# A change to a kernel

A Trainium2 kernel in raw Bass. Each change is traced through the code before it is run; then its result is given, and at the end why.

## The inputs

The reference program's inputs, by name, type and shape:

~~~text
x: float32 [12500, 128]
src: int32 [412500]
dst: int32 [412500]
edge_attr_50: float32 [412500, 50]
edge_weight: float32 [412500]
L0_gnn_W1: float32 [128, 128]
L0_gnn_b1: float32 [128]
L0_gnn_W2: float32 [128, 128]
L0_gnn_b2: float32 [128]
L1_gnn_lin1_w: float32 [128, 128]
L1_gnn_nn_w1: float32 [128, 50]
L1_gnn_nn_b1: float32 [128]
L1_gnn_nn_w2: float32 [128, 128]
L1_gnn_nn_b2: float32 [128]
L1_gnn_lin2_w: float32 [128, 128]
L1_gnn_lin2_b: float32 [128]
~~~

## The kernel

This version passes the check below. Parts that the changes do not touch are left out, as marked.

~~~python
from contextlib import ExitStack
import concourse.bass as bass
from concourse import mybir
D = 128
P = 128
N = 12500
E = 412500
GAUSS = 50
UNIT = 512
G = UNIT // P
UNITS = -(-N // UNIT)
NPAD = UNITS * UNIT
SUB = 8
HALF = SUB // 2
HE = HALF * P
TE = SUB * P
T = -(-E // TE)
EPAD = T * TE
NGRP = -(-T // P)
WIN = 42
KEEP = 3 * WIN
MAXJOBS = T * (-(-N // WIN))
LN_EPS = 1e-5
CREDIT = 4
# ... lines 25 to 30 left out
PARTS = 4
PT = -(-T // PARTS)
PART_COLS = PT * SUB
TURN = 3
SLOTS = TURN * PT
PART_ROWS = SLOTS * BLOCK
TABLES = 2
# ... lines 38 to 44 stand in the diff
PAIRS = NB + SUB
PLAN_STEPS = 9
assert SUMMING % 2 == 0 and TABLE_TILES % 2 == 0
assert PT * TE // BLOCK + NB < SLOTS and NB < PT
def edge_network_kernel(nc, x_rows, x_cols, src_cols, dst_cols, w_cols, dst_rows,
                        attr_cols, W1, b1, W2, b2, lin1T, nn1T, nn2T, nnb2, lin2T, lin2b, out):
    f32, i32, i16, bf16 = mybir.dt.float32, mybir.dt.int32, mybir.dt.int16, mybir.dt.bfloat16
# ... lines 52 to 54 left out
    ds = bass.ds
    ctx = ExitStack()
    with ctx:
        def sb(name, shape, dt):
            return ctx.enter_context(nc.sbuf_tensor(name, shape, dt))
        def sem(name):
            return ctx.enter_context(nc.semaphore(name))
# ... lines 62 to 73 stand in the diff
        meta = sb("meta", [P, T * SUB, 2], f32)
        base = sb("base", [P, T + 1], i32)
        basef = sb("basef", [P, T], f32)
        nwin = sb("nwin", [P, T + 1], i32)
        ident = sb("ident", [P, P], f32)
        lower = sb("lower", [P, P], bf16)
        ones16 = sb("ones16", [P, P], bf16)
# ... lines 81 to 89 left out
        pidx = sb("pidx", [P, 1], f32)
        spare_rows = sb("spare_rows", [P, SUB], f32)
        half_pi = sb("half_pi", [P, 1], f32)
        eps = sb("eps", [P, 1], f32)
        ones3 = sb("ones3", [P, P], bf16)
        bias3 = {n: sb(f"bias3_{n}", [P, HE], bf16) for n in ("b2", "nnb2", "lin2b")}
        zero = sb("zero", [P, 4 * RW], f32)
        zero16 = sb("zero16", [P, P], bf16)
        ends = sb("ends", [P, PARTS * PT], i32)
        tail = sb("tail", [P, 1], i32)
        slot_node = sb("slot_node", [P, PARTS * SLOTS + TURN], i32)
        slot_row = sb("slot_row", [P, PARTS * SLOTS + TURN], i32)
        w_sb = {n: sb(f"w_{n}", [P, D], f32) for n in ("W1", "W2", "lin1T", "nn2T", "lin2T")}
        nn1 = sb("nn1", [P, D], f32)
        b1c = sb("b1c", [P, 1], f32)
        bank = [ctx.enter_context(nc.psum_tensor(f"bank{i}", [P, 512], f32)) for i in range(8)]
        aggT = sb("aggT", [D, NPAD + P], f32)
        x_loaded = sem("x_loaded")
        gathered = [sem(f"gathered{s}") for s in range(SUB)]
        landed = [[sem(f"landed{k}_{h}") for h in range(2)] for k in range(2)]
        with ExitStack() as c0:
# ... lines 111 to 122 left out
            src_cols_in, dst_cols_in, w_in = sem("src_cols_in"), sem("dst_cols_in"), sem("w_in")
# ... lines 124 to 127 left out
            s_dv, parted, bucketed, turns_done, env_steps = (
                sem(n) for n in ("window_steps", "src_parted", "bucketed", "turns_done", "envelope_steps"))
            g = [min(P, T - P * i) for i in range(NGRP)]
            COLS = T * SUB
            bucket_i = aggT[:, 0:COLS].bitcast(i32)
            place_i = aggT[:, COLS:2 * COLS].bitcast(i32)
# ... lines 134 to 136 left out
            with nc.Block() as block:
                @block.sync
                def _(sp):
                    for i in range(NGRP):
                        sp.dma_start(rows_i[0:g[i], i, :], dst_rows[P * i:P * i + g[i], :]).then_inc(dst_in[i], 16)
                    sp.dma_start(wgt[:, :], w_cols).then_inc(w_in, 16)
# ... lines 143 to 146 left out
                    sp.dma_start(base[:, 0:T], base_d[0:T, :].rearrange("t o -> o t").broadcast_to([P, T])).then_inc(s_tab, 16)
                    sp.dma_start(nwin[:, 0:T], nwin_d[0:T, :].rearrange("t o -> o t").broadcast_to([P, T])).then_inc(s_tab, 16)
                    for i in range(NGRP):
                        sp.wait_ge(dst_half, i + 1)
                        sp.dma_start(dst16[P * i:P * i + g[i], :], rows_h[0:g[i], i, :]).then_inc(s_st, 16)
                    sp.wait_ge(s_st, 16 * NGRP)
# ... lines 153 to 159 stand in the diff
                    act.dma_start(nn1[0:GAUSS + 1, :], nn1T).then_inc(nn1_in, 16)
                    act.dma_start(dst_i, dst_cols).then_inc(dst_cols_in, 16)
                    for i in range(NGRP):
                        act.wait_ge(dst_in[i], 16)
                        nc.scalar.activation(rows_h[0:g[i], i, :], rows_i[0:g[i], i, :], ACT.Copy).then_inc(dst_half, 1)
                    act.wait_ge(dst_cols_in, 16)
                    nc.scalar.activation(dstf[:, :], dst_i, ACT.Copy)
                    act.wait_ge(parted, 1)
                    nc.scalar.activation(bucket16[:, :], bucket_i, ACT.Copy).then_inc(bucketed, 1)
                    act.wait_ge(parted, 2)
# ... lines 170 to 179 left out
                def _(pool):
# ... lines 181 to 222 left out
                    for i, n in enumerate(("b2", "nnb2", "lin2b")):
                        for k in range(3):
                            pool.dma_start(bias3[n][k:k + 1, :], bpart[0:1, k, i, :, :].rearrange("o a d -> o (a d)")).then_inc(s_b3, 16)
                    pool.wait_ge(s_b3, 16 * 9)
                    for s in range(SUB):
                        pool.wait_ge(gathered[s], 16)
                @block.vector
                def _(dve):
# ... lines 231 to 236 stand in the diff
                    hi, mid, lo = (bpart[0:1, k, :, 0, :] for k in range(3))
                    dve.tensor_copy(hi, brow[:, :, :]).then_inc(s_split, 1)
# ... lines 239 to 245 left out
                    dve.tensor_copy(bpart[:, :, :, 1:4, :].rearrange("o k i a d -> o (k i) a d"),
                                    bpart[:, :, :, 0:1, :].rearrange("o k i a d -> o (k i) a d")
                                    .broadcast_to([1, 9, 3, D])).then_inc(s_split, 1)
# ... lines 249 to 255 left out
                    dve.tensor_scalar(span_f[:, :], most[:, :], (WIN - 1) / 2, 1.0 / WIN, ALU.subtract, ALU.mult).then_inc(s_dv, 1)
                    dve.wait_ge(s_dv, 2 * NGRP + 2)
                    dve.tensor_single_scalar(span_f[:, :], span_f[:, :], MAGIC, ALU.add).then_inc(s_dv, 1)
# ... lines 259 to 266 stand in the diff
                    dve.tensor_scalar(turned, turned, MAGIC, -2 * CUTOFF, ALU.subtract, ALU.mult).then_inc(turns_done, 1)
                    dve.wait_ge(turns_done, 2)
                    dve.tensor_tensor(turned, wgt[:, :], turned, ALU.add).then_inc(turns_done, 1)
                    dve.wait_ge(s_pool, 18)
                    for k in range(3):
                        dve.tensor_scalar(past[:, k:k + 1], pidx[:, :], float(WIN * (k + 1)), -float(WIN) if k < 2 else -float(2 * NPAD),
                                          ALU.is_ge, ALU.mult).then_inc(past_set, 1)
                    for k in range(3):
                        dve.wait_ge(past_set, 3 + k)
                        dve.tensor_tensor(pidx[:, :], pidx[:, :], past[:, k:k + 1], ALU.add).then_inc(past_set, 1)
# ... lines 277 to 282 left out
        with ExitStack() as c1:
            def sb1(name, shape, dt):
                return c1.enter_context(nc.sbuf_tensor(name, shape, dt))
            with ExitStack() as c2:
                def sb2(name, shape, dt):
                    return c2.enter_context(nc.sbuf_tensor(name, shape, dt))
                gidx = [sb2(f"gidx{h}", [P, HALF], i32) for h in range(2)]
# ... lines 290 to 296 left out
                attr = sb2("attr", [P, 2, HE], f32)
                soft1 = [sb2(f"soft1_{h}", [P, HE], f32) for h in range(2)]
                hid = sb2("hid", [P, 2, HE], f32)
                cnt_i, blocks_i = sb2("bucket_rows_i", [P, 1], i32), sb2("bucket_blocks_i", [P, 1], i32)
                blocks, next_row = sb2("bucket_blocks", [P, P], f32), sb2("next_row", [P, 1], f32)
                at_or_past, used = sb2("at_or_past", [P, SLOTS], bf16), sb2("used_rows", [P, SLOTS], f32)
                turns_f = sb2("turns_f", [P, 2], f32)
                weights_in = sem("weights_in")
                gidx_ready = [sem(f"gidx_ready{h}") for h in range(2)]
                summed, onehot_ready, fixed_set = sem("summed"), sem("onehot_ready"), sem("fixed_set")
                flushed, rel_set, passed, passed_sp = sem("flushed"), sem("rel_set"), sem("passed_pool"), sem("passed_sp")
# ... lines 308 to 314 left out
                attr_padded, attr_in = sem("attr_padded"), sem("attr_in")
                z1_set, abs1, exp1, ln1, hid_set = (sem(n) for n in ("z1_set", "abs1", "exp1", "ln1", "hid_set"))
                hid_st = sem("hid_stored")
                blocks_cleared = sem("blocks_cleared")
                parts = [(q, q * PT, min((q + 1) * PT, T)) for q in range(PARTS)]
                def made(k, h):
                    return 2 * k + h + 1
                def taken_up(k, h):
                    return 2 * k + h + 3
                with nc.Block() as block:
                    @block.sync
                    def _(sp):
                        sp.dma_start(aggT[:, 0:NPAD], x_cols).then_inc(x_loaded, 16)
                        for n, v in (("W1", W1), ("W2", W2), ("lin1T", lin1T), ("nn2T", nn2T), ("lin2T", lin2T)):
                            sp.dma_start(w_sb[n][:, :], v).then_inc(weights_in, 16)
                        sp.dma_start(b1c[:, :], b1).then_inc(weights_in, 16)
                        def store_hidden(t):
# ... lines 332 to 360 stand in the diff
                            nc.scalar.activation(soft1[h][:, :], bank[2 + h][:, :], ACT.Abs).then_inc(abs1, 1)
                            act.wait_ge(abs1, made(t, h))
                            nc.scalar.activation(soft1[h][:, :], soft1[h][:, :], ACT.Exp, scale=-1.0).then_inc(exp1, 1)
                            act.wait_ge(exp1, made(t, h))
# ... lines 365 to 383 stand in the diff
                    def _(pool):
                        jobs = TileTable(pool, "pool0", nwin)
                        with pool.Fori(0, T) as t:
                            windows = jobs.windows()
                            with pool.Fori(0, windows):
                                j = jobs.number()
                                for s in range(SUB):
# ... lines 391 to 397 stand in the diff
                                        bass.IndirectOffsetOnAxis(ap=gidx[s // HALF][:, s % HALF:s % HALF + 1], axis=0),
                                    ).then_inc(gathered[s], 16)
                                jobs.step()
                    @block.tensor
                    def _(pe):
# ... lines 403 to 411 left out
                        nc.tensor.matmul(bank[0][:, 0:WIN], lower[:, :], zero16[:, 0:WIN], start=True, stop=True).then_inc(summed, SUB)
                        for h in range(2):
                            nc.tensor.matmul(bank[2 + h][:, :], ident[:, :], zero[:, 0:HE], start=True, stop=True).then_inc(z1_set, 1)
                        pe.sem_inc(counted, 1)
                        jobs = TileTable(pe, "pe0", nwin)
                        for q, first, past_last in parts:
                            plan_part(q)
                            with pe.Fori(first, past_last) as t:
                                windows = jobs.windows()
# ... lines 421 to 424 left out
                                for s in range(SUB):
                                    ins = nc.tensor.matmul(in_tile, ones16[:, :], oha[:, s, :], start=(s == 0), stop=(s == SUB - 1))
# ... lines 427 to 444 left out
                    def _(dve):
# ... lines 446 to 458 left out
                        def hidden(t, h):
# ... lines 460 to 462 left out
                        def plan_part(q):
# ... lines 464 to 483 left out
                            at = slice(q * SLOTS, (q + 1) * SLOTS)
# ... lines 485 to 496 left out
                        for q, first, past_last in parts:
                            plan_part(q)
                            with dve.Fori(first, past_last) as t:
# ... lines 500 to 505 left out
                                windows = jobs.windows()
                                with dve.Fori(0, windows):
                                    j = jobs.number()
                                    node = jobs.first_node()
# ... lines 510 to 512 left out
                                    for s in range(SUB):
                                        ins = dve.tensor_scalar(onehot[:, s, :], cols[:, 0:WIN], rel[:, s:s + 1], wgt[:, ds(here + s, 1)],
# ... lines 515 to 538 left out
                                if q + 1 < PARTS:
                                    dve.wait_ge(bucket_counts, NB + t)
                                    count_bucket(dve, counts, bucket16, cols, hits, q + 1, t - first).then_inc(bucket_counts, 1)
# ... lines 542 to 553 left out
                        dve.tensor_single_scalar(tail[:, :], turns_f[:, 1:2], MAGIC, ALU.subtract)
            layer0_nodes(nc, sem, sb1, aggT, x_rows, x1_d, h1_parts, w_sb, b1c, bias3, ones3, ident, eps, zero, spare, bank, landed)
# ... lines 556 to 562 stand in the diff
def done(c, h):
# ... lines 564 to 569 stand in the diff
class TileTable:
    def __init__(self, engine, name, nwin, base=None):
        self.engine, self.nwin, self.base = engine, nwin, base
        self.job, self.count, self.next_count, self.node, self.next_node = (
            engine.alloc_register(f"{name}_{r}") for r in ("job", "count", "next_count", "node", "next_node"))
        engine.reg_mov(self.job, 0)
# ... lines 576 to 578 left out
    def windows(self):
        self.engine.reg_mov(self.count, self.next_count)
        if self.base is not None:
            self.engine.reg_mov(self.node, self.next_node)
        return self.engine.snap(self.count, min_val=1, max_val=-(-N // WIN))
    def number(self):
        return self.engine.snap(self.job, min_val=0, max_val=MAXJOBS)
    def first_node(self):
        return self.engine.snap(self.node, min_val=0, max_val=NPAD - WIN)
    def read_ahead(self, t):
        self.engine.reg_load(self.next_count, self.nwin[0:1, bass.ds(t + 1, 1)])
        if self.base is not None:
            self.engine.reg_load(self.next_node, self.base[0:1, bass.ds(t + 1, 1)])
    def step(self):
        self.engine.reg_add(self.job, self.job, 1)
        if self.base is not None:
            self.engine.reg_add(self.node, self.node, WIN)
class RowTable:
    def __init__(self, engine, name):
        self.engine = engine
        self.sent = [engine.alloc_register(f"{name}_sent{b}") for b in range(2)]
        for b in range(2):
            engine.reg_mov(self.sent[b], 0)
    def number(self, b):
        return self.engine.snap(self.sent[b], min_val=0, max_val=MAXJOBS)
    def step(self, b):
        self.engine.reg_add(self.sent[b], self.sent[b], 1)
# ... lines 606 to 619 stand in the diff
                             mybir.AluOpType.is_equal, mybir.AluOpType.add, accum_out=counts[:, bass.ds(b, 1)])
def prime(engine, spare, semaphore, zero):
    engine.dma_start(spare, zero[0:1, 0:16]).then_inc(semaphore, 16)
def wait_apart(engine, semaphore, value, passed):
    engine.wait_ge(semaphore, value)
    engine.sem_inc(passed, 1)
# ... lines 626 to 674 left out
def layer0_nodes(nc, sem, sbuf, aggT, x_rows, x1_d, h1_parts, w_sb, b1c, bias3, ones3, ident, eps, zero, spare, bank, landed):
    f32, bf16, i32 = mybir.dt.float32, mybir.dt.bfloat16, mybir.dt.int32
# ... lines 677 to 684 left out
    hid, std_set, x1T_set, h1_set, high_set, mid_set = (sem(f"n_{n}") for n in ("hid", "std", "x1T", "h1", "high", "mid"))
# ... lines 686 to 690 left out
    with nc.Block() as block:
        @block.sync
        def _(sp):
# ... lines 694 to 713 left out
        def _(pe):
# ... lines 715 to 727 left out
            def turn(c, h):
# ... lines 729 to 731 left out
                for g in range(G):
                    ins = nc.tensor.transpose(bank[4 + k][:, g * P:g * P + P], x1[k][:, g, :], ident[:, :])
                ins.then_inc(turned, 1)
            def linear(c, h):
# ... lines 736 to 738 left out
                for g in range(G):
                    ins = nc.tensor.matmul(bank[6 + k][:, g * P:g * P + P], x1T[k][:, g * P:g * P + P], w_sb["lin1T"][:, :],
# ... lines 741 to 747 left out
        def _(act):
# ... lines 749 to 763 left out
            def take_h1(c, h):
                k = h % 2
                act.wait_ge(lin, done(c, h))
                act.wait_ge(rest_set, freed(c, h))
                nc.scalar.activation(h1[k][:, :, :], bank[6 + k][:, :].rearrange("p (g d) -> p g d", g=G),
                                     ACT.Copy).then_inc(h1_set, 1)
                act.wait_ge(parts_stored[k], 16 * (turns(c, h) + 1))
                act.wait_ge(h1_set, done(c, h))
                nc.scalar.activation(parts[k][:, :, 0, :], h1[k][:, :, :], ACT.Copy).then_inc(high_set, 1)
                act.wait_ge(rest_set, done(c, h))
                nc.scalar.activation(parts[k][:, :, 2, :], rest[k][:, :, :], ACT.Copy).then_inc(mid_set, 1)
# ... lines 775 to 783 left out
        def _(pool):
# ... lines 785 to 792 left out
        def _(dve):
# ... lines 794 to 800 left out
            def norm(c, h):
                k = h % 2
                dve.wait_ge(std_set, done(c, h))
                dve.wait_ge(x1_stored[k], 16 * (turns(c, h) + 1))
                wait_apart(dve, turned, freed(c, h), passed)
                layer_norm_rows(dve, steps, passed, c, h, y[k], mean_var[k], std[k], rstd[k], x1[k])
            def second_part(c, h):
                k = h % 2
                dve.wait_ge(high_set, done(c, h))
                dve.wait_ge(parts_set, freed(c, h))
                dve.tensor_tensor(rest[k][:, :, :], h1[k][:, :, :], parts[k][:, :, 0, :], ALU.subtract).then_inc(rest_set, 1)
            def third_part(c, h):
                k = h % 2
                dve.wait_ge(mid_set, done(c, h))
                dve.wait_ge(rest_set, done(c, h))
                dve.tensor_tensor(parts[k][:, :, 1, :], rest[k][:, :, :], parts[k][:, :, 2, :], ALU.subtract).then_inc(parts_set, 1)
            for s in (rest_set, parts_set):
                dve.sem_inc(s, CREDIT)
# ... lines 819 to 843 stand in the diff
    hot_set, summed1, added = (sem(n) for n in ("hot_set", "summed1", "added"))
    alone = PT + BEHIND
    most_pairs = (PARTS * PT - SUMMING) // 2
    pairs = SUMMING // 2
    def room(sent):
        return 16 * HALF * (sent + 1)
# ... lines 850 to 855 left out
    with nc.Block() as block:
        @block.sync
        def _(sp):
# ... lines 859 to 892 stand in the diff
                    wait_apart(sp, summed1, first_slot(c, k), passed_sp)
                sp.dma_start(block_rows[k][:, :, :, :].rearrange("p u g d -> p u (g d)"),
# ... lines 895 to 915 stand in the diff
                with sp.Fori(first, past_last) as c:
                    for k in range(2):
                        tile_beside_sums(c, k, sorted_d[tables[k]])
            for b in range(2):
                for h in range(2):
                    wait_apart(sp, landed[b][h], room(sent.number(b)), passed_sp)
            with sp.Fori(0, tail_pairs(sp)) as c:
                for k in range(2):
                    find_blocks(*following(c + pairs, k))
                    load_blocks(*following(c + pairs, k), sorted_d[TABLES - 1])
# ... lines 926 to 957 stand in the diff
                    pe.wait_ge(hot_set, first_slot(c, k) + u + 1)
                    for s in range(HALF):
# ... lines 960 to 974 stand in the diff
                for k in range(2):
                    sum_turn(c + pairs, k)
        @block.scalar
        def _(act):
            jobs = TileTable(act, "act1", nwin)
            sent = RowTable(act, "act1")
            def softplus_2(j, h):
                act.wait_ge(z2_set, done(j, h))
                act.wait_ge(filt_set, freed(j, h))
                nc.scalar.activation(soft2[h][:, :], bank[2 + h][:, :], ACT.Abs).then_inc(abs2, 1)
                act.wait_ge(abs2, done(j, h))
                nc.scalar.activation(soft2[h][:, :], soft2[h][:, :], ACT.Exp, scale=-1.0).then_inc(exp2, 1)
                act.wait_ge(exp2, done(j, h))
                nc.scalar.activation(soft2[h][:, :], soft2[h][:, :], ACT.Ln, bias=0.5, scale=0.5).then_inc(ln2, 1)
# ... lines 989 to 995 stand in the diff
                    j = jobs.number()
                    softplus_2(j, 0)
                    put_meta(b, 0, here)
                    jobs.read_ahead(t)
                    softplus_2(j, 1)
                    put_meta(b, 1, here)
                    jobs.step()
                    sent.step(b)
# ... lines 1004 to 1013 stand in the diff
            sent = RowTable(pool, "pool1")
            def scatter(j, b, h, table):
                pool.wait_ge(sidx_set, done(j, h))
                pool.wait_ge(meta_set, done(j, h))
                for s in range(HALF):
                    if s == 0:
                        wait_apart(pool, msg_set, done(j, h), passed)
                    else:
                        pool.sem_inc(passed, 1)
                    pool.indirect_dma_start(table, bass.IndirectOffsetOnAxis(ap=sidx[b][h][:, s:s + 1], axis=0),
                                            rows[b][h][:, s, :], None).then_inc(landed[b][h], 16)
            def windows_of(t, b, table):
                windows = jobs.windows()
                with pool.Fori(0, windows):
                    j = jobs.number()
                    scatter(j, b, 0, table)
                    jobs.read_ahead(t)
                    scatter(j, b, 1, table)
# ... lines 1032 to 1038 stand in the diff
        @block.vector
        def _(dve):
# ... lines 1041 to 1050 stand in the diff
                dve.wait_ge(off_set, 4 * j + 1)
                dve.tensor_tensor(off[:, :], off[:, :], off[:, :], ALU.mult).then_inc(off_set, 1)
                dve.wait_ge(off_set, 4 * j + 3)
                dve.scalar_tensor_tensor(aside[:, :], off[:, :], WIN * WIN / 4, away[:, :], ALU.is_gt, ALU.mult).then_inc(off_set, 1)
            def message(j, b, h, here):
                dve.wait_ge(ln2, done(j, h))
                dve.wait_ge(msg_set, freed(j, h))
                dve.scalar_tensor_tensor(filt[h][:, :], bank[2 + h][:, :], 0.0, soft2[h][:, :], ALU.max, ALU.add).then_inc(filt_set, 1)
                dve.wait_ge(off_set, 4 * j + 4)
# ... lines 1060 to 1073 stand in the diff
                dve.wait_ge(rel_set, t + j0 + 1)
                dve.tensor_single_scalar(lowest[:, :], basef[:, ds(t, 1)], (WIN - 1) / 2, ALU.add)
                dve.tensor_tensor(rel0[:, :], pidx[:, :], basef[:, ds(t, 1)], ALU.add).then_inc(rel_set, 1)
# ... lines 1077 to 1083 stand in the diff
                    message(j, b, 1, here)
                    dve.tensor_single_scalar(lowest[:, :], lowest[:, :], float(WIN), ALU.add)
                    dve.tensor_single_scalar(rel0[:, :], rel0[:, :], float(WIN), ALU.add).then_inc(rel_set, 1)
                    jobs.step()
                    sent.step(b)
            def hot_block(c, k, u):
# ... lines 1090 to 1092 left out
                dve.tensor_tensor(hot[u][:, :, :], cols[:, :].rearrange("p (o n) -> p o n", o=1).broadcast_to([P, HALF, P]),
                                  block_rows[k][:, u, :, D:D + 1].broadcast_to([P, HALF, P]), ALU.is_equal).then_inc(hot_set, 1)
            def add_turn(c, k):
                for u in range(TURN):
                    dve.reg_load(nodes[u], slot_node[0:1, ds(first_slot(c, k) + u, 1)])
                for u in range(TURN):
                    at = dve.snap(nodes[u], min_val=0, max_val=NPAD)
                    dve.wait_ge(summed1, first_slot(c, k) + u + 1 + TURN)
                    dve.wait_ge(added, first_slot(c, k) + u + TURN)
                    dve.tensor_tensor(aggT[:, ds(at, P)], aggT[:, ds(at, P)], sums[u][:, 0:P], ALU.add).then_inc(added, 1)
# ... lines 1103 to 1111 stand in the diff
                    dve.memset(rows[b][h][:, :, D + 1:RW], 0.0)
            in_pairs(dve, 0, alone, windows_of)
            for u in range(TURN):
# ... lines 1115 to 1121 stand in the diff
                    add_turn(c + pairs, k)
def layer1_nodes(nc, sem, sbuf, x1_d, aggT, lin2T, bias3, ones3, ident, eps, zero, spare, bank, out):
    f32 = mybir.dt.float32
    ALU, ACT = mybir.AluOpType, mybir.ActivationFunctionType
    two = lambda name, shape: [sbuf(f"f_{name}{k}", shape, f32) for k in range(2)]
    x1, y, o = (two(n, [P, G, D]) for n in ("x1", "y", "o"))
# ... lines 1128 to 1135 left out
    with nc.Block() as block:
        @block.sync
        def _(sp):
# ... lines 1139 to 1144 left out
        def _(pe):
            def linear(u):
# ... lines 1147 to 1149 left out
                for g in range(G):
                    at = u * UNIT + g * P
                    ins = nc.tensor.matmul(bank[2 + k][:, g * P:g * P + P], aggT[:, at:at + P], lin2T[:, :],
# ... lines 1153 to 1158 left out
        def _(act):
# ... lines 1160 to 1174 left out
        def _(pool):
# ... lines 1176 to 1185 left out
        def _(dve):
# ... lines 1187 to 1207 left out
    x, src, dst, attr, w = (np.asarray(a) for a in (x, src, dst, edge_attr_50, edge_weight))
# ... lines 1209 to 1214 left out
    at = np.zeros((1 + GAUSS, EPAD), attr.dtype)
    at[0] = 1
# ... lines 1217 to 1221 left out
    ins = {
        "x_rows": xp, "x_cols": tr(xp), "src_cols": cols(src), "dst_cols": cols(dst), "w_cols": cols(w),
        "dst_rows": dst.reshape(T, TE), "attr_cols": at,
        "W1": np.asarray(L0_gnn_W1), "b1": np.asarray(L0_gnn_b1).reshape(D, 1), "W2": np.asarray(L0_gnn_W2),
        "b2": row(L0_gnn_b2), "lin1T": tr(L1_gnn_lin1_w),
        "nn1T": np.concatenate([row(L1_gnn_nn_b1), tr(L1_gnn_nn_w1)]), "nn2T": tr(L1_gnn_nn_w2),
# ... lines 1228 to 1235 left out
~~~

## The check

Each version is built for the chip and then run in the instruction-level simulator with its race detector on. The run must end, and the outputs must be finite and agree with the reference within bounds. A version can fail by a data race, a semaphore race, a deadlock, NaN or inf, wrong values, a read of memory that it has not written, or a refusal by the build. The simulator fills memory that was never written with NaN and refuses most reads of bytes that still belong to an earlier tile.

## Change 1, to the kernel above

~~~diff
--- before.py
+++ after.py
@@ -38,7 +38,7 @@
 TABLE_PARTS = PARTS // TABLES
 TABLE_TILES = TABLE_PARTS * PT
 TABROWS = TABLE_PARTS * PART_ROWS
-BEHIND = 4
+BEHIND = 6
 SPIN = 6
 SPIN0 = 3
 SUMMING = T - PT - BEHIND
@@ -62,12 +62,12 @@
         dst16 = nc.dram_tensor("dst16", [T, TE], i16, kind="Internal").ap()
         base_d = nc.dram_tensor("base_d", [NGRP * P, 1], i32, kind="Internal").ap()
         nwin_d = nc.dram_tensor("nwin_d", [NGRP * P, 1], i32, kind="Internal").ap()
-        hid_d = nc.dram_tensor("hidden", [T + 1, 2, P, HE], f32, kind="Internal").ap()
+        hid_d = nc.dram_tensor("hidden", [T + 2, 2, P, HE], f32, kind="Internal").ap()
         x1_d = nc.dram_tensor("x1_d", [NPAD, D], f32, kind="Internal").ap()
         h1_parts = nc.dram_tensor("h1_parts", [NPAD, 3 * D], bf16, kind="Internal").ap()
         spare = nc.dram_tensor("spare", [32, 16], f32, kind="Internal").ap()
         sorted_d = [nc.dram_tensor(f"sorted_messages{k}", [TABROWS + TE, RW], f32, kind="Internal").ap() for k in range(TABLES)]
-        srci = sb("srci", [P, T * SUB], i32)
+        srci = sb("srci", [P, (T + 1) * SUB], i32)
         dstf = sb("dstf", [P, T * SUB], f32)
         wgt = sb("wgt", [P, T * SUB], f32)
         rank = sb("rank", [P, T * SUB], f32)
@@ -153,7 +153,7 @@
                     sp.wait_ge(s_tab, 32)
                 @block.scalar
                 def _(act):
-                    act.dma_start(srci[:, :], src_cols).then_inc(src_cols_in, 16)
+                    act.dma_start(srci[:, 0:COLS], src_cols).then_inc(src_cols_in, 16)
                     for i, v in enumerate((b2, nnb2, lin2b)):
                         act.dma_start(brow[0:1, i, :], v).then_inc(s_brow, 16)
                     act.wait_ge(padded, 5)
@@ -231,6 +231,7 @@
                     dve.memset(least[:, :], 0).then_inc(cleared, 1)
                     dve.memset(most[:, :], 0).then_inc(cleared, 1)
                     dve.memset(slot_node[:, PARTS * SLOTS:], NPAD)
+                    dve.memset(srci[:, T * SUB:], 0)
                     dve.memset(slot_row[:, PARTS * SLOTS:], 0)
                     dve.wait_ge(cleared, 2)
                     dve.wait_ge(s_brow, 48)
@@ -259,8 +260,8 @@
                     dve.wait_ge(s_dv, 2 * NGRP + 3)
                     dve.tensor_single_scalar(most[:, :], span_f[:, :], MAGIC - 1, ALU.subtract).then_inc(s_win, 1)
                     dve.wait_ge(src_cols_in, 16)
-                    dve.tensor_single_scalar(bucket_i, srci[:, :], 7, ALU.arith_shift_right).then_inc(parted, 1)
-                    dve.tensor_single_scalar(place_i, srci[:, :], P - 1, ALU.bitwise_and).then_inc(parted, 1)
+                    dve.tensor_single_scalar(bucket_i, srci[:, 0:COLS], 7, ALU.arith_shift_right).then_inc(parted, 1)
+                    dve.tensor_single_scalar(place_i, srci[:, 0:COLS], P - 1, ALU.bitwise_and).then_inc(parted, 1)
                     dve.wait_ge(w_in, 16)
                     dve.tensor_scalar(turned, wgt[:, :], 1.0 / (2 * CUTOFF), MAGIC, ALU.mult, ALU.add).then_inc(turns_done, 1)
                     dve.wait_ge(turns_done, 1)
@@ -332,29 +333,30 @@
                             wait_apart(sp, hid_set, taken_up(t, 1), passed_sp)
                             sp.dma_start(hid_d[ds(t, 1), :, :, :].rearrange("o h p e -> p (o h) e"), hid[:, :, :]).then_inc(hid_st, 16)
                         prime(sp, spare[16:17, :], hid_st, zero)
-                        sp.wait_ge(attr_padded, 1)
                         end = sp.alloc_register("sp0_end")
                         for k in range(TABLES):
                             with sp.Fori(k * TABLE_TILES, min((k + 1) * TABLE_TILES, T)) as t:
-                                wait_apart(sp, z1_set, made(t, 1), passed_sp)
-                                sp.dma_start(attr[0:GAUSS + 1, :, :].rearrange("a h e -> a (h e)"), attr_cols[:, ds(t * TE, TE)]).then_inc(attr_in, 16)
                                 store_hidden(t)
                                 wait_apart(sp, ends_ready, t + 1, passed_sp)
                                 sp.reg_load(end, ends[0:1, ds(t, 1)])
                                 row = sp.snap(end, min_val=0, max_val=TABROWS - BLOCK)
                                 sp.dma_start(sorted_d[k][ds(row, BLOCK), :].rearrange("(p g) d -> p (g d)", p=P), zero[:, :]).then_inc(blocks_cleared, 16)
                         store_hidden(T)
+                        sp.dma_start(hid_d[T + 1, :, :, :].rearrange("h p e -> p h e"), hid[:, :, :]).then_inc(hid_st, 16)
                         for q in range(PARTS):
                             sp.reg_load(end, ends[0:1, q * PT + NB:q * PT + NB + 1])
                             row = sp.snap(end, min_val=0, max_val=TABROWS - BLOCK)
                             sp.dma_start(sorted_d[q // TABLE_PARTS][ds(row, 2 * BLOCK), :].rearrange("(k p g) d -> p k (g d)", k=2, p=P),
                                          zero[:, :].rearrange("p (o e) -> p o e", o=1).broadcast_to([P, 2, 4 * RW])).then_inc(blocks_cleared, 16)
-                        sp.wait_ge(hid_st, 16 * (T + 2))
+                        sp.wait_ge(hid_st, 16 * (T + 3))
                         sp.wait_ge(blocks_cleared, 16 * (T + PARTS))
                         sp.wait_ge(weights_in, 16 * 6)
                         sp.wait_ge(x_loaded, 16)
                     @block.scalar
                     def _(act):
+                        def load_attributes(t):
+                            act.wait_ge(z1_set, made(t, 1))
+                            act.dma_start(attr[0:GAUSS + 1, :, :].rearrange("a h e -> a (h e)"), attr_cols[:, ds(t * TE, TE)]).then_inc(attr_in, 16)
                         def soft_1(t, h):
                             act.wait_ge(z1_set, made(t, h))
                             act.wait_ge(hid_set, made(t, h))
@@ -365,19 +367,22 @@
                             nc.scalar.activation(soft1[h][:, :], soft1[h][:, :], ACT.Ln, bias=0.5, scale=0.5).then_inc(ln1, 1)
                         nc.scalar.preload_act_table_set("natural_log_exp_and_others")
                         jobs = TileTable(act, "act0", nwin)
+                        def copy_indices(t, h):
+                            for s in range(HALF * h, HALF * h + HALF):
+                                act.wait_ge(gathered[s], 16 * (jobs.number() + 1))
+                            nc.scalar.activation(gidx[h][:, :], srci[:, ds(t * SUB + HALF * h, HALF)],
+                                                 ACT.Copy).then_inc(gidx_ready[h], 1)
+                        copy_indices(0, 0)
+                        act.wait_ge(attr_padded, 1)
                         with act.Fori(0, T) as t:
-                            windows = jobs.windows()
-                            with act.Fori(0, windows):
-                                j = jobs.number()
-                                jobs.read_ahead(t)
-                                for h in range(2):
-                                    for s in range(HALF * h, HALF * h + HALF):
-                                        act.wait_ge(gathered[s], 16 * (j + 1))
-                                    nc.scalar.activation(gidx[h][:, :], srci[:, ds(t * SUB + HALF * h, HALF)],
-                                                         ACT.Copy).then_inc(gidx_ready[h], 1)
+                            copy_indices(t, 1)
+                            with act.Fori(0, jobs.windows()):
                                 jobs.step()
-                            for h in range(2):
-                                soft_1(t, h)
+                            jobs.read_ahead(t)
+                            soft_1(t, 0)
+                            copy_indices(t + 1, 0)
+                            load_attributes(t)
+                            soft_1(t, 1)
                         for h in range(2):
                             soft_1(T, h)
                     @block.gpsimd
@@ -391,7 +396,7 @@
                                     if s == HALF + 1:
                                         jobs.read_ahead(t)
                                     if s % HALF == 0:
-                                        pool.wait_ge(gidx_ready[s // HALF], j + 1)
+                                        pool.wait_ge(gidx_ready[s // HALF], t + 1)
                                     wait_apart(pool, summed, SUB * j + s + 1, passed)
                                     pool.indirect_dma_start(
                                         xg[s][:, :], None, x_rows,
@@ -556,7 +561,7 @@
         with ExitStack() as c4:
             layer1_edges(nc, sem, lambda n, s, d: c4.enter_context(nc.sbuf_tensor(n, s, d)), dst16, hid_d,
                          h1_parts, sorted_d, dstf, rank, meta, cols, basef, base, nwin, pidx, spare_rows,
-                         ones3, landed, bias3, w_sb["nn2T"], bank, aggT, slot_node, slot_row, tail)
+                         ones3, landed, bias3, w_sb["nn2T"], wgt, bank, aggT, slot_node, slot_row, tail)
         with ExitStack() as c6:
             layer1_nodes(nc, sem, lambda n, s, d: c6.enter_context(nc.sbuf_tensor(n, s, d)), x1_d, aggT, w_sb["lin2T"],
                          bias3, ones3, ident, eps, zero, spare, bank, out)
@@ -564,6 +569,8 @@
     return 2 * c + h + CREDIT + 1
 def freed(c, h):
     return 2 * c + h + CREDIT - 1
+def freed_in_set(n, h):
+    return 2 * n + h + CREDIT - 1
 def spin(nc, unread, ones3, bias3, times):
     for _ in range(times):
         nc.tensor.matmul(unread[:, :], ones3[:, :], bias3["b2"][:, :], start=True, stop=True)
@@ -606,14 +613,14 @@
 def in_pairs(engine, first, past_last, tile):
     if first % 2:
         with engine.Fori(first, first + 1) as t:
-            tile(t, 1)
+            tile(t, 1, first // 2)
     even = first + first % 2
     with engine.Fori(0, (past_last - even) // 2) as c:
         for b in range(2):
-            tile(c * 2 + (even + b), b)
+            tile(c * 2 + (even + b), b, c + even // 2)
     if past_last % 2:
         with engine.Fori(past_last - 1, past_last) as t:
-            tile(t, 0)
+            tile(t, 0, past_last // 2)
 def count_bucket(dve, counts, bucket16, cols, hits, q, b):
     first, past_last = q * PART_COLS, min((q + 1) * PART_COLS, T * SUB)
     return dve.tensor_scalar(hits[:, 0:past_last - first], bucket16[:, first:past_last], cols[:, bass.ds(b, 1)], 0.0,
@@ -819,25 +826,25 @@
             dve.sem_inc(steps, 2 * LN_STEPS)
             in_turn(dve, (2, residual), (0, third_part), (2, norm), (1, second_part))
 def layer1_edges(nc, sem, sbuf, dst16, hid_d, h1_parts, sorted_d, dstf, rank, meta, cols, basef, base, nwin,
-                 pidx, spare_rows, ones3, landed, bias3, nn2T, bank, aggT, slot_node, slot_row, tail):
+                 pidx, spare_rows, ones3, landed, bias3, nn2T, wgt, bank, aggT, slot_node, slot_row, tail):
     f32, i32, i16, bf16 = mybir.dt.float32, mybir.dt.int32, mybir.dt.int16, mybir.dt.bfloat16
     ALU, ACT, ds = mybir.AluOpType, mybir.ActivationFunctionType, bass.ds
-    hid = sbuf("e_hid", [P, 2, HE], f32)
+    hid = [wgt[:, TE * b:TE * b + TE].rearrange("p (h e) -> p h e", h=2) for b in range(2)]
     soft2 = [sbuf(f"soft2_{h}", [P, HE], f32) for h in range(2)]
     filt = [sbuf(f"filt{h}", [P, HE], f32) for h in range(2)]
     rows = [[sbuf(f"rows{b}_{h}", [P, HALF, RW], f32) for h in range(2)] for b in range(2)]
     sidx = [[sbuf(f"sidx{b}_{h}", [P, HALF], i32) for h in range(2)] for b in range(2)]
-    dstb, ohT = sbuf("dstb", [P, TE], i16), sbuf("ohT", [P, TE], bf16)
-    h1w = sbuf("h1w", [P, D], bf16)
+    dstb, ohT = ([sbuf(f"{n}{b}", [P, TE], dt) for b in range(2)] for n, dt in (("dstb", i16), ("ohT", bf16)))
+    h1w = [sbuf(f"h1w{b}", [P, D], bf16) for b in range(2)]
     rel0, lowest = sbuf("rel0", [P, 1], f32), sbuf("lowest", [P, 1], f32)
     off, away, aside = (sbuf(n, [P, SUB], f32) for n in ("off", "away", "aside"))
     block_rows = [sbuf(f"block_rows{k}", [P, TURN, HALF, RW], f32) for k in range(2)]
     hot = [sbuf(f"hot{u}", [P, HALF, P], f32) for u in range(TURN)]
     sums = [bank[0], bank[1], bank[6]]
-    hid_in = sem("hid_in")
-    dstb_in, h1w_in = sem("dstb_in"), sem("h1w_in")
-    z2_set, taken, abs2, exp2, ln2 = (sem(n) for n in ("z2_set", "taken_set", "abs2", "exp2", "ln2"))
-    oh_set, filt_set, msg_set, meta_set, sidx_set = (sem(n) for n in ("oh_set", "filt_set", "msg_set", "meta_set", "sidx_set"))
+    hid_in, dstb_in, h1w_in, oh_set, taken = ([sem(f"{n}{b}") for b in range(2)]
+                                              for n in ("hid_in", "dstb_in", "h1w_in", "oh_set", "taken_set"))
+    z2_set, abs2, exp2, ln2 = (sem(n) for n in ("z2_set", "abs2", "exp2", "ln2"))
+    filt_set, msg_set, meta_set, sidx_set = (sem(n) for n in ("filt_set", "msg_set", "meta_set", "sidx_set"))
     off_set, rel_set, zeros_set = sem("off_set"), sem("rel1_set"), sem("zeros_set")
     passed, passed_sp = sem("e_passed_pool"), sem("e_passed_sp")
     block_in = [sem(f"block_in{k}") for k in range(2)]
@@ -859,34 +866,20 @@
             jobs = TileTable(sp, "sp1", nwin, base)
             at = sp.alloc_register("sp1_turn_row")
             sent = RowTable(sp, "sp1")
-            begun = [[sp.alloc_register(f"sp1_begun{b}_{k}") for k in range(4)] for b in range(2)]
-            def load_hidden(t):
-                for b in range(2):
-                    sp.reg_mov(begun[b][3], begun[b][2])
-                    sp.reg_mov(begun[b][2], begun[b][1])
-                    sp.reg_mov(begun[b][1], begun[b][0])
-                    sp.reg_mov(begun[b][0], sent.sent[b])
-                j = jobs.number()
-                wait_apart(sp, z2_set, freed(j, 1), passed_sp)
-                sp.dma_start(hid[:, :, :], hid_d[ds(t + 1, 1), :, :, :].rearrange("o h p e -> p (o h) e")).then_inc(hid_in, 16)
             def load_windows(t, b):
                 windows = jobs.windows()
                 with sp.Fori(0, windows):
-                    j = jobs.number()
+                    n = sent.number(b)
                     node = jobs.first_node()
-                    wait_apart(sp, oh_set, j + 1, passed_sp)
-                    sp.dma_start(dstb[:, :], dst16[ds(t, 1), :].broadcast_to([P, TE])).then_inc(dstb_in, 16)
-                    wait_apart(sp, taken, freed(j, 1), passed_sp)
-                    sp.dma_start(h1w[0:KEEP, :], h1_parts[ds(node, WIN), :].rearrange("r (k d) -> k r d", k=3)).then_inc(h1w_in, 16)
+                    wait_apart(sp, oh_set[b], n + 1, passed_sp)
+                    sp.dma_start(dstb[b][:, :], dst16[ds(t, 1), :].broadcast_to([P, TE])).then_inc(dstb_in[b], 16)
+                    wait_apart(sp, taken[b], freed_in_set(n, 1), passed_sp)
+                    sp.dma_start(h1w[b][0:KEEP, :], h1_parts[ds(node, WIN), :].rearrange("r (k d) -> k r d", k=3)).then_inc(h1w_in[b], 16)
                     jobs.read_ahead(t)
                     jobs.step()
                     sent.step(b)
             def find_blocks(c, k):
                 sp.reg_load(at, slot_row[0:1, ds(first_slot(c, k), 1)])
-            def written():
-                for b in range(2):
-                    for h in range(2):
-                        wait_apart(sp, landed[b][h], room(sp.snap(begun[b][3], min_val=0, max_val=MAXJOBS)), passed_sp)
             def load_blocks(c, k, table, used=True):
                 row = sp.snap(at, min_val=0, max_val=TABROWS - TURN * BLOCK)
                 if used:
@@ -895,21 +888,14 @@
                              table[ds(row, TURN * BLOCK), :].rearrange("(u p g) d -> p u (g d)", u=TURN, p=P)).then_inc(block_in[k], 16)
             def tile_beside_sums(c, k, table):
                 t = c * 2 + (alone + k)
-                load_hidden(t)
                 load_windows(t, (alone + k) % 2)
                 find_blocks(*following(c, k))
-                written()
                 load_blocks(*following(c, k), table)
-            def tile_alone(t, b):
-                load_hidden(t)
+            def tile_alone(t, b, n):
                 load_windows(t, b)
-            for b in range(2):
-                for k in range(4):
-                    sp.reg_mov(begun[b][k], 0)
-            sp.wait_ge(zeros_set, 1)
+            sp.wait_ge(zeros_set, 2)
             in_pairs(sp, 0, alone, tile_alone)
             find_blocks(0, 0)
-            written()
             load_blocks(0, 0, sorted_d[0], used=False)
             change = TABLE_TILES // 2 - 1
             for first, past_last, tables in ((0, change, (0, 0)), (change, change + 1, (0, 1)), (change + 1, pairs, (1, 1))):
@@ -926,32 +912,37 @@
         @block.tensor
         def _(pe):
             jobs = TileTable(pe, "pe1", nwin)
-            def second_layer(t, j, h):
+            used = RowTable(pe, "pe1")
+            def second_layer(b, n, j, h):
                 pe.wait_ge(filt_set, freed(j, h))
                 nc.tensor.matmul(bank[2 + h][:, :], ones3[:, :], bias3["nnb2"][:, :], start=True, stop=False)
-                pe.wait_ge(hid_in, 16 * (t + 1))
+                pe.wait_ge(hid_in[b], 16 * (n + 1))
                 for s in range(HALF):
-                    ins = nc.tensor.matmul(bank[2 + h][:, s * P:s * P + P], hid[:, h, s * P:s * P + P], nn2T[:, :],
+                    ins = nc.tensor.matmul(bank[2 + h][:, s * P:s * P + P], hid[b][:, h, s * P:s * P + P], nn2T[:, :],
                                            start=False, stop=(s == HALF - 1))
                 ins.then_inc(z2_set, 1)
-            def take_h1(j, h):
-                pe.wait_ge(oh_set, j + 2)
-                pe.wait_ge(h1w_in, 16 * (j + 1))
+            def take_h1(b, j, h):
+                pe.wait_ge(oh_set[b], used.number(b) + 2)
+                pe.wait_ge(h1w_in[b], 16 * (used.number(b) + 1))
                 pe.wait_ge(msg_set, freed(j, h))
                 for s in range(HALF):
                     at = h * HE + s * P
-                    ins = nc.tensor.matmul(bank[4 + h][:, s * P:s * P + P], ohT[:, at:at + P], h1w[:, :], start=True, stop=True)
-                ins.then_inc(taken, 1)
-            def windows_of(t):
+                    ins = nc.tensor.matmul(bank[4 + h][:, s * P:s * P + P], ohT[b][:, at:at + P], h1w[b][:, :], start=True, stop=True)
+                ins.then_inc(taken[b], 1)
+            def windows_of(t, b, n):
                 windows = jobs.windows()
                 with pe.Fori(0, windows):
                     j = jobs.number()
-                    second_layer(t, j, 0)
-                    second_layer(t, j, 1)
+                    second_layer(b, n, j, 0)
+                    second_layer(b, n, j, 1)
                     jobs.read_ahead(t)
-                    take_h1(j, 0)
-                    take_h1(j, 1)
+                    take_h1(b, j, 0)
+                    take_h1(b, j, 1)
                     jobs.step()
+                    used.step(b)
+            def tile_alone(t, b, n):
+                windows_of(t, b, n)
+                spin(nc, bank[7], ones3, bias3, SPIN)
             def sum_turn(c, k):
                 for u in range(TURN):
                     pe.wait_ge(added, first_slot(c, k) + u + 1)
@@ -960,15 +951,13 @@
                         ins = nc.tensor.matmul(sums[u][:, 0:P], block_rows[k][:, u, s, 0:D], hot[u][:, s, :],
                                                start=(s == 0), stop=(s == HALF - 1))
                     ins.then_inc(summed1, 1)
-            for s in (z2_set, taken):
+            for s in (z2_set, *taken):
                 pe.sem_inc(s, CREDIT)
             pe.sem_inc(summed1, TURN)
-            with pe.Fori(0, alone) as t:
-                windows_of(t)
-                spin(nc, bank[7], ones3, bias3, SPIN)
+            in_pairs(pe, 0, alone, tile_alone)
             with pe.Fori(0, pairs) as c:
                 for k in range(2):
-                    windows_of(c * 2 + (alone + k))
+                    windows_of(c * 2 + (alone + k), (alone + k) % 2, c + (alone + k) // 2)
                     sum_turn(c, k)
                     spin(nc, bank[7], ones3, bias3, SPIN)
             with pe.Fori(0, tail_pairs(pe)) as c:
@@ -989,7 +978,10 @@
             def put_meta(b, h, here):
                 act.wait_ge(landed[b][h], room(sent.number(b)))
                 nc.scalar.activation(rows[b][h][:, :, D:D + 1], meta[:, ds(here + h * HALF, HALF), 0:1], ACT.Copy).then_inc(meta_set, 1)
-            def windows_of(t, b):
+            def load_hidden(t, b):
+                act.dma_start(hid[b][:, :, :], hid_d[ds(t + 1, 1), :, :, :].rearrange("o h p e -> p (o h) e")).then_inc(hid_in[b], 16)
+            def windows_of(t, b, n):
+                load_hidden(t + 1, 1 - b)
                 windows = jobs.windows()
                 here = act.snap(t * SUB, min_val=0, max_val=(T - 1) * SUB)
                 with act.Fori(0, windows):
@@ -1004,10 +996,11 @@
             nc.scalar.preload_act_table_set("natural_log_exp_and_others")
             for s in (abs2, exp2, ln2, meta_set):
                 act.sem_inc(s, CREDIT)
+            load_hidden(0, 0)
             in_pairs(act, 0, alone, windows_of)
             with act.Fori(0, pairs) as c:
                 for k in range(2):
-                    windows_of(c * 2 + (alone + k), (alone + k) % 2)
+                    windows_of(c * 2 + (alone + k), (alone + k) % 2, c + (alone + k) // 2)
         @block.gpsimd
         def _(pool):
             jobs = TileTable(pool, "pool1", nwin)
@@ -1032,7 +1025,7 @@
                     jobs.step()
                     sent.step(b)
             for k in range(TABLES):
-                in_pairs(pool, k * TABLE_TILES, min((k + 1) * TABLE_TILES, T), lambda t, b: windows_of(t, b, sorted_d[k]))
+                in_pairs(pool, k * TABLE_TILES, min((k + 1) * TABLE_TILES, T), lambda t, b, n: windows_of(t, b, sorted_d[k]))
             for b in range(2):
                 for h in range(2):
                     pool.wait_ge(landed[b][h], room(sent.number(b)))
@@ -1041,10 +1034,10 @@
             jobs = TileTable(dve, "dve1", nwin)
             sent = RowTable(dve, "dve1")
             nodes = [dve.alloc_register(f"dve1_node{u}") for u in range(TURN)]
-            def one_hot(j):
-                dve.wait_ge(dstb_in, 16 * (j + 1))
-                dve.wait_ge(taken, freed(j, 1))
-                dve.tensor_single_scalar(ohT[:, :], dstb[:, :], rel0[:, 0:1], ALU.is_equal).then_inc(oh_set, 1)
+            def one_hot(b):
+                dve.wait_ge(dstb_in[b], 16 * (sent.number(b) + 1))
+                dve.wait_ge(taken[b], freed_in_set(sent.number(b), 1))
+                dve.tensor_single_scalar(ohT[b][:, :], dstb[b][:, :], rel0[:, 0:1], ALU.is_equal).then_inc(oh_set[b], 1)
             def find_rows(j, here):
                 dve.tensor_single_scalar(off[:, :], dstf[:, ds(here, SUB)], lowest[:, 0:1], ALU.subtract).then_inc(off_set, 1)
                 dve.tensor_tensor(away[:, :], rank[:, ds(here, SUB)], spare_rows[:, :], ALU.subtract).then_inc(off_set, 1)
@@ -1060,14 +1053,14 @@
                 dve.wait_ge(landed[b][h], room(sent.number(b)))
                 dve.tensor_tensor(sidx[b][h][:, :], rank[:, ds(here + h * HALF, HALF)], aside[:, h * HALF:(h + 1) * HALF],
                                   ALU.subtract).then_inc(sidx_set, 1)
-                dve.wait_ge(taken, done(j, h))
+                dve.wait_ge(taken[b], freed_in_set(sent.number(b), h) + 2)
                 dve.wait_ge(filt_set, done(j, h))
                 for s in range(HALF):
                     part = slice(s * D, (s + 1) * D)
                     ins = dve.scalar_tensor_tensor(rows[b][h][:, s, 0:D], filt[h][:, part], meta[:, ds(here + (h * HALF + s), 1), 1],
                                                    bank[4 + h][:, part], ALU.mult, ALU.mult)
                 ins.then_inc(msg_set, 1)
-            def windows_of(t, b):
+            def windows_of(t, b, n):
                 windows = jobs.windows()
                 j0 = jobs.number()
                 here = dve.snap(t * SUB, min_val=0, max_val=(T - 1) * SUB)
@@ -1077,7 +1070,7 @@
                 with dve.Fori(0, windows):
                     j = jobs.number()
                     dve.wait_ge(rel_set, t + j + 2)
-                    one_hot(j)
+                    one_hot(b)
                     find_rows(j, here)
                     jobs.read_ahead(t)
                     message(j, b, 0, here)
@@ -1103,9 +1096,10 @@
                     hot_block(*following(c, k), u)
             for s in (filt_set, msg_set, sidx_set):
                 dve.sem_inc(s, CREDIT)
-            for s in (oh_set, rel_set):
+            for s in (*oh_set, rel_set):
                 dve.sem_inc(s, 1)
-            dve.memset(h1w[:, :], 0.0).then_inc(zeros_set, 1)
+            for b in range(2):
+                dve.memset(h1w[b][:, :], 0.0).then_inc(zeros_set, 1)
             dve.memset(aggT[:, NPAD:NPAD + P], 0.0).then_inc(added, TURN)
             for b in range(2):
                 for h in range(2):
@@ -1115,7 +1109,7 @@
                 hot_block(0, 0, u)
             with dve.Fori(0, pairs) as c:
                 for k in range(2):
-                    windows_of(c * 2 + (alone + k), (alone + k) % 2)
+                    windows_of(c * 2 + (alone + k), (alone + k) % 2, c + (alone + k) // 2)
                     add_turn(c, k)
             with dve.Fori(0, tail_pairs(dve)) as c:
                 for k in range(2):
~~~

### Trace

1. The diff, in order.
- `BEHIND` goes from 4 to 6, so `SUMMING` and `alone` move.
- `hid_d` gets row T+1. `srci` gets 8 columns, zeroed by a new memset, and its load and splits are cut to `0:COLS`.
- Layer 0 SP loses the `attr` load and stores row T+1. `hid_st` is awaited at 16*(T+3).
- Layer 0 ACT copies `gidx` once per tile, half 0 one tile early, and loads `attr`. Pool waits `gidx_ready` at t+1.
- `wgt` is passed on, `freed_in_set` is new, and `in_pairs` hands over n.
- Layer 1: `hid` becomes two views of `wgt`. `dstb`, `ohT` and `h1w` become pairs, and five semaphores become pairs.
- SP loses `load_hidden`, `begun` and `written()`. ACT loads `hid` one tile ahead. PE and DVE index by set.

2. Constants. T = 403, PT = 101, `SUMMING` = 403-101-6 = 296 (even), `alone` = 107, `pairs` = 148. `TABLE_TILES` = 202, even. Tiles: 107 + 296 = 403. The asserts on `SUMMING` and `TABLE_TILES` hold.

3. `srci`. It is 404*8 columns and the DMA fills 3224. `dve.memset(srci[:, T * SUB:], 0)` writes the other 8, which are disjoint. `copy_indices(t + 1, 0)` at t = 402 reads columns 3224..3227, zeroed in the earlier block. In bounds and written.

4. Does one `gidx` copy per tile suffice? Every window of a tile used the same `srci` slice, so its contents do not change. Pool needs `gidx_ready[0]` at t+1: the copy before the loop gives 1, and tile t gives t+2. `gidx_ready[1]` reaches t+1 from `copy_indices(t, 1)`. Overwriting `gidx[0]` waits `gathered[s] >= 16*(jobs.number()+1)` after all steps of tile t, with the primed 16, so every gather that reads it has landed. No later gather on those semaphores can start without the new copy.

5. Could ACT's new order lock? `load_attributes(t)` follows `copy_indices(t + 1, 0)`, which needs gathers s = 0..3 of tile t's last window J. That gather waits `summed >= 8J+s+1`, meaning window J-1 is summed through s. With one window per tile, J-1 belongs to tile t-1 and does not need z1 of tile t. With two windows, PE must sum the first window of tile t without attr(t) or `hidden(t, 1)`. The placement of z1 and `hidden` among the windows is in left-out lines. 1024 edges at about 33 per node span about 31 nodes against `WIN` 42, if `dst` is sorted and evenly spread, so one window is the usual count. No cycle is shown.

6. `attr` reuse. `act.wait_ge(z1_set, made(t, 1))` is 2t+2; the two priming matmuls give 2 for t = 0, later values mean z1(t-1,1) is complete. `attr_padded` is awaited before the loop. The removed SP waits have both returned on ACT.

7. `hid_st`: prime 1, `store_hidden` 0..T gives T+1, the extra row 1, total T+3 = 406 increments of 16. This matches. Row T+1 takes the same source as row T, read only.

8. `hid` in `wgt`: the views cover columns 0..2047 of 3224. The printed reader of `wgt`, the one-hot, ends with an earlier block. Row loaded for tile t is t+1, and the last prefetch reads row 404 = T+1, written in step 7. Nothing waits for that last load; it lands in `wgt`, which no printed later line touches.

9. Does the prefetch overwrite live data? `load_hidden(t + 1, 1 - b)` replaces tile t-1's data. ACT had just passed `z2_set >= done(j, 1)` for the last window of t-1, and `second_layer(..., 1)` increments after its last matmul. The Trainium skill's TensorE page states that matmuls complete in program order, so both halves have been read. PE waits `hid_in[b] >= 16*(n+1)`. Tile 0: n = 0. Tile 106: n = 53, b = 0. Tile 107: b = 1, c + 53 = 53. Tile 108: b = 0, 54. Tile 402: c = 147, k = 1, n = 201. Each is t//2, the count of earlier loads in that set.

10. Paired one-hot buffers. With n earlier windows in set b: `oh_set[b]` starts at 1, SP waits n+1 before refilling `dstb[b]`, and PE waits n+2. `taken[b]` starts at 4 and gains 2 per window. SP and DVE wait 2n+4, which is n windows taken; `message` waits 2n+h+5, exactly this half. n = 0 gives 1, 2, 4 and 5, all reachable. The unused rows of both `h1w` buffers are zeroed and SP waits `zeros_set` 2 before the DMA that PE waits on. `rel0` changes only after `message(j, b, 1)` has waited for `taken[b]`, so the one-hot read of it is over.

11. Removal of `written()`: is each block read after its scatters? The Trainium skill's DMA page says two DMAs are ordered only by the first one's completion semaphore. Turn r is loaded by SP in tile 106+r, and part p begins at turn 101p. Take tile t with one window per tile and last window n of set b. SP passed `oh_set[b] >= n+1`, so `one_hot` n-1 (tile t-2) completed. DVE before it passed `landed[b][h] >= room(n-2)` for both halves in `message` of tile t-4, so windows 0..n-3 landed, up to tile t-6. For the other set, `message` of tile t-3 was passed, so tiles up to t-5 landed. At t = 106, tiles through 100 = PT-1 have landed: exactly part 0. For parts 1 and 2, tiles 207 and 308 cover 201 and 302. More windows per tile only bring n-3 nearer. This is why `BEHIND` is 6. Part 3 starts at turn 303, past 296, in the tail, where SP waits `landed` itself.

12. Does the chain carry exact counts? Wait value 64*(m+1) in `message` of window m comes when only m windows have been scattered in that set, because `msg_set` for m is not yet raised. The count is full, so no partial completion satisfies it.

13. SP now runs up to two tiles ahead, bounded by `taken[b]` and `summed1`. Load of turn r+1 needs the release of its block buffer, by PE's earlier turns, and `taken` of tile 105+r; neither waits on that load. No cycle.

14. Build side. Layer 1 space changes by -4096 + 2048 + 2048 + 256 = +256 bytes, `srci` by +32; the total cannot be formed. Five more semaphores are used. `lambda t, b, n` and the other tile functions match `in_pairs`. HBM to SBUF loads on ACT are legal.

15. Weighing. No fault follows from printed lines. The riskiest new access is `load_blocks` without its own landing wait; `wait_apart(sp, oh_set[b], n + 1, passed_sp)` with DVE's `landed` wait closes it with no tile to spare. Remaining doubts are multi-window tiles in layer 0 and the unseen space margin. A pass is expected.

Verdict before the run: it passes the check (chance of passing: 77 in 100).

### Result

The version failed with a semaphore race.

~~~text
SemaphoreRace: The program ends on core 0 but no engine of the core is ordered after these semaphore increments. Wait for each on core 0 before the program ends (a plain Pool drain also waits for Pool's own DMAs):
  semaphore $193 hid_in1: Activation (I-4245) (incremented it to 3232)
~~~

## Trying a fix

Step 8 found this. `load_hidden(t + 1, 1 - b)` at t = 402 is the 202nd load on `hid_in1`, 16 * 202 = 3232, and no one waits for it. The repair must await that count; ACT, which issues the load, can do so after its last loop.

~~~diff
--- before.py
+++ after.py
@@ -1002,4 +1002,5 @@
                 for k in range(2):
                     windows_of(c * 2 + (alone + k), (alone + k) % 2, c + (alone + k) // 2)
+            act.wait_ge(hid_in[T % 2], 16 * (T // 2 + 1))
         @block.gpsimd
         def _(pool):
~~~

T = 403 gives `hid_in[1]` and 3232, the full count of that set's 202 loads, so the wait ends and orders the last increments before the program ends. The load needs nothing after it, so no lock arises, and no memory is added. The count for set 0 is already awaited by PE. The message names only this semaphore; wrong values or a fault hidden behind the end check remain a small risk. Chance of passing: 93 in 100.

The patched version passed the check.

The run confirms that the program now ends without the race; it was not run on a chip. The patch cures the fault: the last load on set 1 completes before the program ends. The prefetch stays whole; only ACT's end is held until that load has landed. A wait on PE after its loops, at the same count, would serve too, or leaving out the prefetch of tile 402, which would also drop the extra `hid_d` row.

## Why change 1 failed

The rule comes from the message: some engine must be ordered after every such increment before the program ends, whether or not the data is read. Before the change the old SP `load_hidden(t)` loaded only for the current tile, so each load had a consumer, and PE's `pe.wait_ge(hid_in, 16 * (t + 1))` in tile 402 covered the last one.

On a chip (not run), the data is unused and lands in `wgt`, which no printed later line touches, so the outputs should be right. The Trainium skill's DMA page asks that a DMA semaphore be 0 at first use. Harm is unlikely, and the objection is in practice the checker's.

The trace in hindsight. Step 8 found the very place and closed it wrongly: "Nothing waits for that last load; it lands in `wgt`, which no printed later line touches." It tested only whether the bytes matter. It also names the one-hot as the printed reader of `wgt`, but the printed lines that fill `turned` in the first block read `wgt` too; they also end before layer 1, so this does no harm. Step 9 then matched PE's waits with the earlier loads in each set, but never set the last wait of each set against that set's total. For set 1 the last wait is in tile 401, with n = 200, and asks for 201 loads out of 202; for set 0 the wait in tile 402 asks for all 202.

The printed code also hinted at the duty: the layer 0 SP block ends with waits on `hid_st`, `blocks_cleared`, `weights_in` and `x_loaded`, and Pool ends its part of `layer1_edges` by waiting `landed`.

Step 15's "No fault follows from printed lines" is therefore false. The counts in steps 7 and 10 and the 256-byte sum in step 14 hold on recount. Step 11's bounds of t-6 and t-5 hold too, but at t = 106 they cover tiles through 101, not only through 100, so "exactly part 0" and step 15's "no tile to spare" are one tile too tight; this has no part in the failure.

To carry over. When a load is moved one trip ahead, count the DMA increments of each semaphore against the highest value waited on it. The prefetch of the last trip has no consumer: either leave it out, or have some engine ordered after its increment before the program ends (by a wait or, for Pool's own DMAs, a plain Pool drain, as the message puts it), even if its data is never read.
